# A change to a kernel

A Trainium2 kernel in Tile. Each change is traced through the code before it is run; then its result is given, and at the end why.

## The inputs

From the reference program:

~~~python
kernel_name = 'mk_gnn_preln_d1_gnn_r8_4a04e2'
_drawn_inputs = setup_inputs
def setup_inputs(seed: int=0):
    np.random.seed(seed)
    _w = jnp.asarray
    def _rec_inputs():
        import jax
        import jax.numpy as jnp
        _gk = jax.random.key(seed)
        x = -0.0003713 + 1 * jax.random.normal(jax.random.fold_in(_gk, 1), (12500, 128), jnp.float32)
        src = jax.random.randint(jax.random.fold_in(_gk, 2), (200000,), 0, 12500, jnp.int32)
        dst = jnp.minimum((12500 * jax.random.uniform(jax.random.fold_in(_gk, 3), (200000,)) ** 2.0).astype(jnp.int32), 99999)
        _o = jnp.argsort(dst, stable=True)
        src = src[_o]
        dst = dst[_o]
        edge_type_4 = jax.random.randint(jax.random.fold_in(_gk, 12), (200000,), 0, 4, jnp.int32)
        return (x, src, dst, edge_type_4)
    x, src, dst, edge_type_4 = _rec_inputs()
    def _L0_gnn_setup():
        import jax, jax.numpy as jnp
        import numpy as np
        N_NODES = 12500
        N_EDGES = 75000
        IN_FEATS = 128
        OUT_FEATS = 128
        N_ETYPES = 4
        key = jax.random.key(seed)
        k_x, k_ei, k_et, k_w, k_b = jax.random.split(key, 5)
        x = jax.random.normal(k_x, (N_NODES, IN_FEATS), dtype=jnp.float32)
        edge_index = jax.random.randint(k_ei, (2, N_EDGES), 0, N_NODES, dtype=jnp.int64)
        edge_types = jax.random.randint(k_et, (N_EDGES,), 0, N_ETYPES, dtype=jnp.int64)
        W = jax.random.normal(k_w, (N_ETYPES, IN_FEATS, OUT_FEATS), dtype=jnp.float32) * (1.0 / np.sqrt(IN_FEATS))
        b = jax.random.normal(k_b, (N_ETYPES, OUT_FEATS), dtype=jnp.float32) * 0.01
        return {'x': x, 'edge_index': edge_index, 'edge_types': edge_types, 'W': W, 'b': b}
    _L0_gnn_all = _L0_gnn_setup()
    _L0_gnn_in = {k: v for k, v in _L0_gnn_all.items() if k in ('W', 'b')}
    del _L0_gnn_all
    return {'x': x, 'src': src, 'dst': dst, 'edge_type_4': edge_type_4, 'L0_gnn_W': _L0_gnn_in['W'], 'L0_gnn_b': _L0_gnn_in['b']}
def setup_inputs(seed=0):
    import zlib
    import numpy as np
    out = dict(_drawn_inputs(seed))
    spreads = {}
    factors = {'L0_gnn_b': 2.754}
    for name, (base, spread) in spreads.items():
        noise = np.random.default_rng([zlib.crc32(name.encode()), seed]).standard_normal(out[name].shape)
        drawn = base * np.exp(spread * noise) if base else spread * noise
        out[name] = jnp.asarray(drawn.astype(out[name].dtype))
    for name, factor in factors.items():
        out[name] = (out[name] * factor).astype(out[name].dtype)
    return out
~~~

## The kernel

This version passes the check below. Parts that the changes do not touch are left out, as marked.

~~~python
from contextlib import ExitStack
import concourse.bass as bass
import concourse.tile as tile
from concourse import mybir
from concourse._compat import with_exitstack
from concourse.masks import make_identity
F32 = mybir.dt.float32
BF16 = mybir.dt.bfloat16
F16 = mybir.dt.float16
F8 = mybir.dt.float8e4
I32 = mybir.dt.int32
U16 = mybir.dt.uint16
AF = mybir.ActivationFunctionType
ALU = mybir.AluOpType
AX = mybir.AxisListType
PSUM = bass.MemoryType.PSUM
DRAM = bass.MemoryType.DRAM
DVE = mybir.EngineType.DVE
P = 128
EPS = 1e-5
XG = 8
G = 16
SG = 4
WIN = 32
LEAD = 2
ROOM = 6
C0 = 496
VBMAX = 112
MANY = 16
HB = 4
# ... lines 31 to 37 stand in the diff
    ctx: ExitStack,
    tc: tile.TileContext,
    x: bass.AP,
    src: bass.AP,
    dst: bass.AP,
    etype: bass.AP,
    w: bass.AP,
    b: bass.AP,
    out: bass.AP,
):
    nc = tc.nc
    N, D = x.shape
    E = src.shape[0]
    NT, _, DO = w.shape
    assert D == P and DO == P
    NW = -(-N // P)
    T = -(-E // P)
    TB = -(-T // P)
    NFULL = E // P
    REST = E - NFULL * P
    D3 = 3 * D
    N3 = 3 * NT
    assert NT * WIN == P
    DENSE = -(-C0 // P)
    E0 = C0 * P
    TM = T - C0
    BM = -(-TM // P)
    assert C0 % 16 == 0 and C0 <= NFULL
    q = E0 / E
    ND = int(N * q**2 + 5 * 2 * q * N * (q * (1 - q) / E) ** 0.5) // 8 * 8 + 8
    caps = []
    for d in range(ND):
        many = E * (((d + 1) / N) ** 0.5 - (d / N) ** 0.5)
        caps.append(max(1, -(-int(many + 6 * many**0.5) // P)))
    levels = [sum(c > k for c in caps) for k in range(max(caps))]
    starts_of = [sum(levels[:k]) for k in range(len(levels) + 1)]
    NS = starts_of[-1]
    ends_in = [12, 8, 4, 3]
    FULL = (TM - sum(ends_in)) // G
    def window_of(c):
        m = min((c - C0) // G, FULL)
        end = (C0 + (m + 1) * G if m < FULL else T) * P / E
        a_node = E * ((end**2 + 1 / N) ** 0.5 - end)
        return next((n for n in range(8, WIN, 2) if (n - 1) * a_node > P + 5 * P**0.5), WIN)
    NDT = -(-ND // P)
    PAIRS = next(
# ... lines 84 to 91 left out
    VB = VBMAX
# ... lines 93 to 103 left out
    def slots_of(u):
        if u[0] is not None and u[0][0] == 0 and u[0][1] >= PAIRS:
            return [(u[0][1], None)]
        got = []
        for v, by in zip(u, (1.0, 256.0)):
# ... lines 109 to 120 left out
    def rows_of(j):
        return min(P, N - j * P)
    def load_nodes(t, j0, j1):
        n = j1 - j0
        if j1 <= NL:
            nc.sync.dma_start(t[:, :n, :], bass.AP(x.tensor, x.offset + j0 * D, [[NW * D, P], [D, n], [1, D]]))
        else:
            rows = x[: (P - 1) * NW, :].rearrange("(p j) d -> p j d", j=NW)
            nc.sync.dma_start(t[: P - 16, :n, :], rows[: P - 16, j0:j1, :])
            nc.sync.dma_start(t[P - 16 : P - 1, :n, :], rows[P - 16 :, j0:j1, :])
            nc.sync.dma_start(t[P - 1 :, :n, :], x[:n, :].rearrange("(p j) d -> p j d", p=1))
    def edge_rows(t, a, c0, c1, rest):
        full = min(c1, NFULL)
        nb = (full - c0) // P
        left = full - c0 - nb * P
        if left or full < c1:
            nc.vector.memset(t[:, nb, :], rest)
            if left:
                rows = a[(c0 + nb * P) * P : full * P].rearrange("(p e) -> p e", e=P)
                even = left // 16 * 16
                for p0, p1 in ((0, even), (even, left)):
                    if p1 > p0:
                        nc.sync.dma_start(t[p0:p1, nb, :], rows[p0:p1])
            if full < c1 and REST:
                nc.sync.dma_start(t[left : left + 1, nb, :REST], a[NFULL * P :].rearrange("(p e) -> p e", p=1))
        if nb:
            nc.sync.dma_start(
                t[:, :nb, :], a[c0 * P : (c0 + nb * P) * P].rearrange("(b p e) -> p b e", p=P, e=P)
            )
    const = ctx.enter_context(tc.tile_pool(name="const", bufs=1))
    dram = ctx.enter_context(tc.tile_pool(name="dram", bufs=1, space=DRAM))
    htab = dram.tile([P * NW, D3], BF16, name="htab")
    sums = dram.tile([NW * P + 2 * P, DO], F32, name="sums")
    srcT = const.tile([P, TURN, P], I32, name="srcT")
    keyT = const.tile([P, TURN, P], F32, name="keyT")
    brow = const.tile([1, TM], I32, name="brow")
    head = const.tile([P, BM], F32, name="head")
    ring = const.tile([P, RING + WIN], F32, name="ring")
    acc = const.tile([P, NDT * P], F32, name="acc")
    wsb = const.tile([P, NT, DO], F32, name="wsb")
    b12 = const.tile([N3, DO], BF16, name="b12")
# ... lines 162 to 168 stand in the diff
    s_ps = mid.enter_context(tc.tile_pool(name="s_ps", bufs=2, space=PSUM))
    y_ps = mid.enter_context(tc.tile_pool(name="y_ps", bufs=1, space=PSUM))
    a_ps = mid.enter_context(tc.tile_pool(name="a_ps", bufs=1, space=PSUM))
    early = ExitStack()
    whats = ExitStack()
    wpool = whats.enter_context(tc.tile_pool(name="what", bufs=1))
    prep = early.enter_context(tc.tile_pool(name="prep", bufs=1))
    npool = early.enter_context(tc.tile_pool(name="nodes", bufs=2))
    aheads = early.enter_context(tc.tile_pool(name="aheads", bufs=4))
    ident = const.tile([P, P], F32, name="ident")
    make_identity(nc, ident)
    ends = const.tile([P, BM, 2], F32, name="ends")
    row_i = const.tile([P, BM], I32, name="row_i")
    nc.gpsimd.iota(row_i, pattern=[[P, BM]], base=0, channel_multiplier=1)
    rowf = const.tile([P, BM], F32, name="rowf")
    nc.vector.tensor_copy(rowf, row_i)
    span = const.tile([P, BM], F32, name="span")
    more = const.tile([P, BM], F32, name="more")
    nc.vector.memset(span, float(window_of(C0)))
    for m in range(G, TM, G):
        wider = window_of(C0 + m) - window_of(C0 + m - G)
        if wider:
            nc.vector.tensor_scalar(more, rowf, m - 0.5, float(wider), ALU.is_gt, ALU.mult)
            nc.vector.tensor_add(span, span, more)
    QB = max(2, DENSE)
    def prep_edges(m0, m1, prep, QB):
        n = m1 - m0
        c0, c1 = C0 + m0 * P, min(C0 + m1 * P, T)
        si = prep.tile([P, QB, P], I32, name="si")
        edge_rows(si, src, c0, c1, 0)
        ty = prep.tile([P, QB, P], I32, name="ty")
        edge_rows(ty, etype, c0, c1, NT)
        di = prep.tile([P, QB, P], I32, name="di")
        edge_rows(di, dst, c0, c1, N - 1)
        if c1 > NFULL and REST:
            r = (NFULL - c0) % P
            nc.sync.dma_start(
                di[r : r + 1, n - 1, REST:], dst[E - (P - REST) :].rearrange("(p e) -> p e", p=1)
            )
        sf = prep.tile([P, QB, P], F32, name="sf")
        nc.vector.tensor_copy(sf[:, :n], si[:, :n])
        pg = x_ps.tile([P, QB, P], F32, name="pt")
        for q in range(n):
            nc.tensor.transpose(pg[:, q, :], sf[:, q, :], ident)
        nc.scalar.copy(srcT[:, m0 % TURN : m0 % TURN + n, :], pg[:, :n, :])
        nc.vector.tensor_copy(head[:, m0:m1], di[:, :n, 0])
        rel = prep.tile([P, QB, P], F32, name="si")
        for q in range(n):
            nc.vector.tensor_scalar(rel[:, q, :], di[:, q, :], head[:, m0 + q : m0 + q + 1], None, ALU.subtract)
        key = prep.tile([P, QB, P], F32, name="sf")
        for q in range(n):
            nc.vector.scalar_tensor_tensor(
                key[:, q, :], ty[:, q, :], span[:, m0 + q : m0 + q + 1], rel[:, q, :], op0=ALU.mult, op1=ALU.add
            )
        pk = x_ps.tile([P, QB, P], F32, name="pt")
        for q in range(n):
            nc.tensor.transpose(pk[:, q, :], key[:, q, :], ident)
        nc.scalar.copy(keyT[:, m0 % TURN : m0 % TURN + n, :], pk[:, :n, :])
# ... lines 227 to 232 stand in the diff
    prep_edges(0, 1, prep, QB)
    first1 = const.tile([P, DENSE], F32, name="first1")
    what = wpool.tile([P, 3, DENSE, P], F16, name="what")
    def prep_dense():
        si = prep.tile([P, QB, P], I32, name="si")
        edge_rows(si, src, 0, C0, 0)
        ty = prep.tile([P, QB, P], I32, name="ty")
        edge_rows(ty, etype, 0, C0, 0)
        di = prep.tile([P, QB, P], I32, name="di")
        edge_rows(di, dst, 0, C0, -1)
        n = slice(0, DENSE)
        nc.vector.tensor_single_scalar(first1, di[:, n, 0], 1.0, op=ALU.add)
        if C0 % P:
            nc.vector.tensor_scalar(
                first1[:, DENSE - 1 :], first1[:, DENSE - 1 :], past[:, 0:1], None, ALU.add
            )
        nc.vector.tensor_scalar(what[:, 0], di[:, n], 1.0, 2047.0, ALU.add, ALU.min)
        lo = prep.tile([P, QB, P], I32, name="sf")
        nc.vector.tensor_single_scalar(lo[:, n], si[:, n], float(-(-(1 << 16) // NW)), op=ALU.mult)
        nc.vector.tensor_single_scalar(lo[:, n], lo[:, n], 16, op=ALU.arith_shift_right)
        bk = prep.tile([P, QB, P], F32, name="rel")
        nc.vector.scalar_tensor_tensor(bk[:, n], lo[:, n], float(-NW), si[:, n], op0=ALU.mult, op1=ALU.add)
        over = prep.tile([P, QB, P], F32, name="key")
        nc.vector.tensor_single_scalar(over[:, n], bk[:, n], -0.5, op=ALU.is_lt)
        nc.vector.tensor_sub(what[:, 1], lo[:, n], over[:, n])
        nc.vector.scalar_tensor_tensor(bk[:, n], over[:, n], float(NW), bk[:, n], op0=ALU.mult, op1=ALU.add)
        nc.vector.tensor_scalar(over[:, n], ty[:, n], 1.0, float(P), ALU.add, ALU.mult)
        nc.vector.scalar_tensor_tensor(
            what[:, 2], bk[:, n], float(NT * P), over[:, n], op0=ALU.mult, op1=ALU.add
        )
    iota_i = prep.tile([P, P], I32, name="iota_i")
    nc.gpsimd.iota(iota_i, pattern=[[1, P]], base=0, channel_multiplier=0)
    iota_b = const.tile([P, P], BF16, name="iota_b")
    nc.vector.tensor_copy(iota_b, iota_i)
    iota_d = prep.tile([P, NB], I32, name="iota_d", bufs=1)
    nc.gpsimd.iota(iota_d, pattern=[[1, NB]], base=1, channel_multiplier=0)
    cidx_i = const.tile([P, DENSE], I32, name="cidx_i")
# ... lines 270 to 299 left out
    def stats(xt, n, r, what, tag):
# ... lines 301 to 309 left out
        nc.vector.scalar_tensor_tensor(
            var[:r, :n], var[:r, :n], 0.25 * D, var[:r, :n], op0=ALU.mult, op1=ALU.mult
        )
        nc.vector.tensor_tensor(var[:r, :n], var[:r, :n], sums2[:r, :n, 1], ALU.add)
        nc.scalar.activation(rstd[:r, :n], var[:r, :n], AF.Sqrt, bias=eps[:r], scale=1.0 / D)
        nc.vector.reciprocal(rstd[:r, :n], rstd[:r, :n])
        nc.vector.scalar_tensor_tensor(
            nmr[:r, :n], sums2[:r, :n, 0], -0.5, rstd[:r, :n], op0=ALU.mult, op1=ALU.mult
        )
        return rstd, nmr
    def normalize(xt, h, n, r, of):
        rstd, nmr = of
        for k in range(n):
            nc.scalar.activation(h(k), xt(k), AF.Relu, bias=nmr[:r, k : k + 1], scale=rstd[:r, k : k + 1])
    seen_x = {}
    def look(j0, j1, r):
        xt = npool.tile([P, XG, D], F32, name="xt", bufs=10)
        load_nodes(xt, j0, j1)
        seen_x[j0] = xt, stats(lambda k: xt[:r, k, :], j1 - j0, r, aheads, "t")
    tabling = []
    def table(j0, j1, r):
        n = j1 - j0
        xt, of = seen_x.pop(j0)
        h = npool.tile([P, XG, D], F32, name="h")
        h3 = npool.tile([P, XG, 3, D], BF16, name="h3")
        normalize(lambda k: xt[:r, k, :], lambda k: h[:r, k, :], n, r, of)
        nc.scalar.copy(h3[:r, :n, 0, :], h[:r, :n, :])
        yield True
        nc.vector.tensor_sub(h[:r, :n, :], h[:r, :n, :], h3[:r, :n, 0, :])
        nc.scalar.copy(h3[:r, :n, 1, :], h[:r, :n, :])
        yield True
        nc.vector.tensor_sub(h3[:r, :n, 2, :], h[:r, :n, :], h3[:r, :n, 1, :])
        nc.sync.dma_start(
            htab.rearrange("(p j) f -> p j f", j=NW)[:, j0:j1, :], h3[:, :n].rearrange("p j c d -> p j (c d)")
        )
    def table_steps():
        for t in list(tabling):
            if next(t, None) is None:
                tabling.remove(t)
    tables = []
    for j0, j1 in ((0, NL), (NL, NW)):
        for j in range(j0, j1, XG):
# ... lines 352 to 383 stand in the diff
        for t in range(NT):
            nc.tensor.matmul(
                pc[t * CG : (t + 1) * CG, :g, :], three, ohv[:, :g, t, :], start=True, stop=True, tile_position=(0, t * CG)
            )
        cnt = spool.tile([P, G * WIN], BF16, name="cnt")[:, : G * win].rearrange("p (g n) -> p g n", g=G)
        nc.scalar.copy(cnt[:, :g], pc[:, :g])
        for i0 in range(0, g, SG):
            i1 = min(i0 + SG, g)
# ... lines 392 to 422 stand in the diff
        xt = outp.tile([P, OT, D], F32, name="xo")
        if nf:
            nc.sync.dma_start(xt[:, :nf, :], x[j0 * P : (j0 + nf) * P, :].rearrange("(j p) d -> p j d", p=P))
        if j0 + nf < j1:
            r = rows_of(j1 - 1)
            nc.sync.dma_start(xt[:r, nf, :], x[(j1 - 1) * P :, :])
        return xt
    def leave(j0, j1, of, c0):
        nf = min(j1, N // P) - j0
        xt = seen_out.pop(j0) if j0 in seen_out else fetch(j0, j1)
        pt = x_ps.tile([P, OT, DO], F32, name="pt")
        for j in range(j0, j1):
# ... lines 435 to 460 stand in the diff
        jb = min(ja + OT, NW, (ja * P // RING + 1) * RING // P)
        flushes.append((ja, jb, 0))
    assert NDT * P <= RING - 512
    def due(jb):
        q = (min(jb * P, N) / N) ** 0.5
        return T * q + 2 + ROOM * (q * (1 - q) * E) ** 0.5 / P - C0
    flushes = [(ja, jb, due(jb)) for ja, jb, _ in flushes]
    r = TM - sum(ends_in) - FULL * G
    sizes = [G] * FULL + ([r] if r else []) + ends_in
    starts = [sum(sizes[:i]) for i in range(len(sizes))]
    final = len(sizes) - 1
    goes = [
        next((i for i in [*range(1, FULL), final - 1] if starts[i] + sizes[i] >= c), final)
        for ja, _, c in flushes
    ]
    bad = const.tile([P, 5], F32, name="bad")
    def check_chunks():
# ... lines 478 to 480 left out
        for (ja, jb, _), i in zip(flushes, goes):
            if starts[i] + sizes[i] < TM:
                nc.vector.tensor_scalar(
                    step, rowf, starts[i] + sizes[i] - 0.5, (jb - ja) * float(P), ALU.is_gt, ALU.mult
# ... lines 485 to 487 left out
        nc.vector.tensor_sub(low, head, low)
        nc.vector.tensor_reduce(hi[:, 0:1], ends[:, :, 0], AX.X, ALU.max)
        nc.vector.tensor_reduce(hi[:, 1:2], ends[:, :, 1], AX.X, ALU.min)
        nc.vector.tensor_reduce(hi[:, 2:3], low, AX.X, ALU.min)
        nc.vector.tensor_reduce(hi[:, 3:4], low, AX.X, ALU.max)
        nc.vector.tensor_single_scalar(bad[:, 0:1], hi[:, 0:1], -0.5, op=ALU.is_gt)
        nc.vector.tensor_single_scalar(bad[:, 1:3], hi[:, 1:3], -0.5, op=ALU.is_lt)
        nc.vector.tensor_single_scalar(bad[:, 3:4], hi[:, 3:4], RING - WIN + 0.5, op=ALU.is_gt)
    def check_all():
        nc.vector.tensor_single_scalar(bad[:, 4:5], most, MANY + 0.5, op=ALU.is_gt)
        many = const.tile([P, 3], F32, name="many")
        nc.vector.tensor_reduce(many[:, 0:1], bad, AX.X, ALU.add)
        nc.vector.tensor_copy(many[:, 1:2], seen)
        nc.vector.tensor_copy(many[:, 2:3], held)
        pb = x_ps.tile([P, 3], F32, name="pt")
# ... lines 503 to 518 left out
    def make_slots(dix):
        pieces = lambda n: [(a, min(a + 512, n)) for a in range(0, n, 512)]
        d1 = dix.tile([P, NS], F16, name="d1")
# ... lines 522 to 528 left out
        def one_hots(of, by, op, a, z):
            got = []
# ... lines 531 to 535 left out
        def first_chunk(a, z):
            below = one_hots(d1, first1, ALU.is_gt, a, z)
            yield True
            pq = x_ps.tile([P, 512], F32, name="pt")
# ... lines 540 to 543 left out
            yield True
            nc.vector.tensor_scalar(qa[:, a:z], pq[:, : z - a], -1.0, 0.0, ALU.add, ALU.max)
        yield from pipelined(first_chunk(a, z) for a, z in pieces(ND))
        d = 0
        while d < ND:
            e = d
            while e < ND and caps[e] == caps[d]:
                e += 1
            nc.vector.tensor_scalar(nth[:, d:e], d1[:, d:e], 0.0, float(caps[d]), ALU.mult, ALU.add)
            d = e
        nc.vector.tensor_add(nth, nth, qa[:, :ND])
        for k, n in enumerate(levels[1:], 1):
            s = slice(starts_of[k], starts_of[k] + n)
            nc.vector.tensor_single_scalar(qa[:, s], qa[:, :n], float(k), op=ALU.add)
            nc.vector.tensor_copy(d1[:, s], d1[:, :n])
        yield True
        def pick_out(q, a, z, before):
            n = z - a
            sels = one_hots(q, cidx, ALU.is_equal, a, z)
            yield True
            pd = x_ps.tile([P, 512], F32, name="pt")
            pv = x_ps.tile([P, 512], F32, name="pt")
            for j in range(DENSE):
                nc.tensor.matmul(pd[:, :n], what[:, 0, j, :], sels[j][:, :n], start=(j == 0), stop=(j == DENSE - 1))
            for j in range(DENSE):
                for v in (1, 2):
                    nc.tensor.matmul(
                        pv[:, :n],
                        what[:, v, j, :],
                        sels[j][:, :n],
                        start=(j == 0 and v == 1),
                        stop=(j == DENSE - 1 and v == 2),
# ... lines 576 to 582 stand in the diff
            else:
                nc.vector.tensor_mul(packed[:, a:z], pv[:, :n], mask[:, :n])
        jobs = []
        for a, z in pieces(NS):
            jobs.append(pick_out(qa, a, z, False))
            if a < ND:
                jobs.append(pick_out(nth, a, min(z, ND), True))
        yield from pipelined(jobs)
        def unpack(a, z):
# ... lines 592 to 598 stand in the diff
            nc.vector.tensor_single_scalar(hk[:, :n], hk[:, :n], NT - 1, op=ALU.bitwise_and)
            ohs = []
# ... lines 601 to 607 stand in the diff
            yield True
            pn = x_ps.tile([N3, 512], F32, name="pt")
            for t in range(NT):
                nc.tensor.matmul(pn[:, :n], pick_a[:, t, :], ohs[t][:, :n], start=(t == 0), stop=(t == NT - 1))
            nc.scalar.copy(cnt12[:, a:z], pn[:, :n])
        for a, z in pieces(NS):
            yield from unpack(a, z)
            yield True
        one, two = slice(PAIRS, ND, 2), slice(PAIRS + 1, ND, 2)
        nc.vector.tensor_scalar(byT, hkT[:, two], 0.5, 255.0, ALU.is_gt, ALU.mult)
        nc.vector.tensor_single_scalar(byT, byT, 1.0, op=ALU.add)
        for of in (loT, hkT):
            nc.vector.tensor_tensor(of[:, one], of[:, one], of[:, two], ALU.add)
        nc.vector.memset(seen, 0.0)
        nc.vector.tensor_reduce(seen[:N3], cnt12, AX.X, ALU.add)
        for a, z in pieces(ND):
            pn = x_ps.tile([P, 512], F32, name="pt")
            todo = [k for k, n in enumerate(levels) if n > a]
            for k in todo:
                n = min(levels[k], z) - a
                nc.tensor.matmul(
# ... lines 629 to 631 left out
                    start=(k == todo[0]),
                    stop=(k == todo[-1]),
                )
            yield True
            nc.vector.tensor_tensor(acc[:, a:z], acc[:, a:z], pn[:, : z - a], ALU.add)
    def count(vs, counts):
        todo = []
        for i, u in enumerate(units(vs)):
            of = slots_of(u)
            todo += [(i, c, by, n == 0, n == len(of) - 1) for n, (c, by) in enumerate(of)]
        both = sdp.tile([P, VB // 2], F32, name="both", bufs=2)
        for s0 in range(0, len(todo), OB):
            part = todo[s0 : s0 + OB]
            o1 = ohp.tile([P, OB, P], BF16, name="o1")
            o2 = ohp.tile([P, OB, NB], BF16, name="o2")
            for k, (i, s, by, first, last) in enumerate(part):
# ... lines 648 to 654 left out
            for k, (i, s, by, first, last) in enumerate(part):
                if first:
                    pb = x_ps.tile([P, NB], F32, name="pt")
# ... lines 658 to 665 left out
                yield (s0 + k + 1) / len(todo)
        n = len(vs) // 2
        bi = sdp.tile([P, VB // 2], I32, name="bi")
        nc.vector.tensor_copy(bi[:, :n], both[:, :n])
        bb = sdp.tile([P, 2, VB // 2], I32, name="bb")
        nc.vector.tensor_single_scalar(bb[:, 0, :n], bi[:, :n], 255, op=ALU.bitwise_and)
        nc.vector.tensor_single_scalar(bb[:, 1, :n], bi[:, :n], 8, op=ALU.arith_shift_right)
        bf = sdp.tile([P, 2, VB // 2], F32, name="bf")
        nc.vector.tensor_copy(bf[:, :, :n], bb[:, :, :n])
        top = sdp.tile([P, 2], F32, name="top")
        nc.vector.tensor_reduce(top[:, 0:1], bf[:, :, :n], AX.XY, ALU.max)
        nc.vector.tensor_reduce(top[:, 1:2], bf[:, :, :n], AX.XY, ALU.add)
        nc.vector.tensor_max(most, most, top[:, 0:1])
        nc.vector.tensor_add(held, held, top[:, 1:2])
    def multiply(vs, counts):
        nv = len(vs)
        counts = counts.bitcast(F8)
        pa = a_ps.tile([P, VB * NT], F32, name="pa")
        for j0 in range(0, NW, HB):
            j1 = min(j0 + HB, NW)
            hs = hsp.tile([P, HB, D3], BF16, name="hs")
            nc.sync.dma_start(hs[:, : j1 - j0, :], htab.rearrange("(p j) f -> p j f", j=NW)[:, j0:j1, :])
            for j in range(j0, j1):
                for c in range(3):
                    nc.tensor.matmul(
                        pa[:, : nv * NT],
                        hs[:, j - j0, c * D : (c + 1) * D],
                        counts[:, j, : nv * NT],
                        start=(j == 0 and c == 0),
                        stop=(j == NW - 1 and c == 2),
                    )
            if j1 < NW:
                yield j1 / NW
        sd = sdp.tile([P, VB // 2, NT, 2], F32, name="sd")
# ... lines 700 to 706 stand in the diff
        while i < nv:
            if vs[i] is None:
                i += 1
                continue
            k, d = vs[i]
            n = next((m for m in range(1, nv - i) if vs[i + m] != (k, d + m)), nv - i)
            nc.vector.tensor_tensor(acc[:, d : d + n], acc[:, d : d + n], py[:, i : i + n], ALU.add)
            i += n
        yield 1.0
    def columns(gi):
        K = NT * window_of(C0 + starts[gi])
        return sizes[gi] * (3 * max(64, K) + 5 * K)
    def pace(gi, part):
        last = FULL - 1
        if gi >= last:
            return 2.0
        own = [columns(i) for i in range(LEAD, last)]
        a_group = (dense_columns() + sum(own)) / len(own)
        n = gi - LEAD
        if n < 0:
            return 0.0
        return ((n + part) * a_group - sum(own[:n]) - part * own[n]) / dense_columns()
    def dense_columns():
        return NSLOTS * float(NB) + sum(len(vs) for vs in batches) * NW * 3.0 * NT
    def dense_work():
# ... lines 732 to 736 left out
        before = None
        for vs in batches + [None]:
            steps = {}
            now = None
            if vs:
                now = vs, dense.tile([P, NW, VB // 2 * NT], U16, name="counts")
                steps[count(*now)] = sum(len(slots_of(u)) for u in units(vs)) * (a_slot if before else alone_slot)
            if before:
                steps[multiply(*before)] = len(before[0]) * a_node
            done = {st: 0.0 for st in steps}
            while done:
                st = min(done, key=done.get)
                part = next(st, None)
# ... lines 750 to 758 left out
    held = const.tile([P, 1], F32, name="held")
    for t in (most, held):
        nc.vector.memset(t, 0.0)
    slots = mid.enter_context(tc.tile_pool(name="slots", bufs=1, side="right"))
    loT = slots.tile([P, NS], F32, name="loT")
    hkT = slots.tile([P, NS], F32, name="hkT")
    byT = slots.tile([P, (ND - PAIRS) // 2], F32, name="byT")
    building = ExitStack()
    dix = building.enter_context(tc.tile_pool(name="dix", bufs=1, side="right"))
    to_slots = make_slots(dix)
    work = None
    dense_out = False
    checked = False
    spent = 0.0
# ... lines 773 to 779 left out
    with nc.allow_non_contiguous_dma(reason="one element per chunk"):
# ... lines 781 to 793 left out
    while tabling:
        table_steps()
    prep_dense()
    for t in (ring, acc):
        nc.scalar.copy(t, zero.to_broadcast(list(t.shape)))
    for m in range(0, TM, TM // 2 + 1):
        part = brow[:, m : min(m + TM // 2 + 1, TM)]
        over = prep.tile([1, TM // 2 + 1], I32, name="over")[:, : part.shape[1]]
        nc.vector.tensor_single_scalar(over, part, RING.bit_length() - 1, op=ALU.arith_shift_right)
        nc.vector.scalar_tensor_tensor(part, over, -float(RING), part, op0=ALU.mult, op1=ALU.add)
        nc.vector.tensor_scalar(part, part, 0.0, float(RING - 1), ALU.max, ALU.min)
    part12 = prep.tile([N3, 3], F32, name="part12")
    nc.vector.tensor_reduce(part12, ident[:N3, :N3].rearrange("p (c t) -> p c t", c=3), AX.X, ALU.add)
    bs = prep.tile([N3, DO], F32, name="bs")
    for c in range(3):
        bh = prep.tile([N3, DO], BF16, name="bh")
        nc.vector.tensor_copy(bh, bf)
        if c == 0:
            nc.vector.tensor_scalar(bs, bh, part12[:, 0:1], None, ALU.mult)
        else:
            nc.vector.scalar_tensor_tensor(bs, bh, part12[:, c : c + 1], bs, op0=ALU.mult, op1=ALU.add)
# ... lines 815 to 819 left out
        for c in range(3):
            k = c * NT + t
            nc.sync.dma_start(b128[t * CG + c : t * CG + c + 1, :], b12[k : k + 1, :])
    for _ in to_slots:
        pass
    prep_edges(1, 3, prep, QB)
    early.close()
    building.close()
    whats.close()
    outp = mid.enter_context(tc.tile_pool(name="outp", bufs=2))
    later = mid.enter_context(tc.tile_pool(name="later", bufs=1))
    counting = mid.enter_context(ExitStack())
    dense = counting.enter_context(tc.tile_pool(name="dense", bufs=2))
    sdp = counting.enter_context(tc.tile_pool(name="sdp", bufs=1))
# ... lines 834 to 854 stand in the diff
            counting.close()
            leaves = [(ja, min(ja + OT, NDT)) for ja in range(0, NDT, OT)]
            late = [(ja, jb) for (ja, jb, _), i in zip(flushes, goes) if i >= gi]
# ... lines 858 to 881 stand in the diff
    with tc.If(rv > 0):
        with tc.tile_pool(name="slow", bufs=1) as slow, tc.tile_pool(name="slow_ps", bufs=1, space=PSUM) as slow_ps:
            zero = slow.tile([P, DO], F32, name="zero")
            nc.vector.memset(zero, 0.0)
            for j in range(NW + 2):
                nc.sync.dma_start(sums[j * P : (j + 1) * P, :], zero)
            bsb = slow.tile([P, NT, DO], F32, name="bsb")
            nc.sync.dma_start(bsb.rearrange("p t o -> p (t o)"), b.rearrange("t o -> (t o)").partition_broadcast(P))
            part_i = slow.tile([P, 1], I32, name="part_i")
            nc.gpsimd.iota(part_i, pattern=[[0, 1]], base=NW * P + P, channel_multiplier=1)
            part_f = slow.tile([P, 1], F32, name="part_f")
            nc.vector.tensor_copy(part_f, part_i)
            before = slow.tile([P, P], F32, name="before")
            nc.gpsimd.affine_select(
# ... lines 896 to 900 left out
            for of, to, rest in ((src, srcS, 0), (dst, dstT, 0), (etype, typT, NT)):
                for q in range(TB):
                    ei = slow.tile([P, 1, P], I32, name="ei")
                    edge_rows(ei, of, q * P, min((q + 1) * P, T), rest)
                    ef = slow.tile([P, P], F32, name="ef")
                    nc.vector.tensor_copy(ef, ei[:, 0, :])
                    pq = slow_ps.tile([P, P], F32, name="pd")
                    nc.tensor.transpose(pq, ef, ident)
                    nc.vector.tensor_copy(to[:, q, :], pq)
# ... lines 910 to 912 left out
            with tc.For_i(0, T, 1) as t:
                d1 = slow.tile([P, 1], F32, name="d1")
                nc.vector.tensor_copy(d1, dstf[:, bass.ds(t, 1)])
                g1 = slow.tile([P, 1], I32, name="g1")
                nc.vector.tensor_copy(g1, srcs[:, bass.ds(t, 1)])
                tf = slow.tile([P, 1], F32, name="tf")
                nc.vector.tensor_copy(tf, typf[:, bass.ds(t, 1)])
                h3 = slow.tile([P, D3], BF16, name="h3")
                nc.gpsimd.indirect_dma_start(
# ... lines 922 to 926 left out
                pd = slow_ps.tile([P, P], F32, name="pd")
# ... lines 928 to 934 left out
                mm = slow.tile([P, DO], F32, name="mm")
# ... lines 936 to 940 left out
                row = slow.tile([P, 1], I32, name="row")
                nc.vector.tensor_copy(row, d1)
                got = slow.tile([P, DO], F32, name="got")
# ... lines 944 to 946 left out
                pe = slow_ps.tile([P, P], F32, name="pd")
# ... lines 948 to 950 left out
                later = slow.tile([P, P], F32, name="later")
# ... lines 952 to 959 left out
                to = slow.tile([P, 1], I32, name="to")
# ... lines 961 to 971 left out
                xo = slow.tile([P, D], F32, name="xo")
# ... lines 973 to 976 left out
def kernel(**inputs):
# ... lines 978 to 982 left out
    for name in _INS:
        a = _np.ascontiguousarray(inputs[name])
        arrays[f"in_{name}_dram"] = a
        args.append(
            nc.dram_tensor(f"in_{name}_dram", a.shape, mybir.dt.from_np(a.dtype), kind="ExternalInput").ap()
        )
    shape = inputs["x"].shape
    args.append(nc.dram_tensor("out_0_dram", shape, F32, kind="ExternalOutput").ap())
# ... lines 991 to 994 left out
~~~

## The check

Each version is built for the chip and then run in the instruction-level simulator with its race detector on. The run must end, and the outputs must be finite and agree with the reference within bounds. A version can fail by a data race, a semaphore race, a deadlock, NaN or inf, wrong values, a read of memory that it has not written, or a refusal by the build. The simulator fills memory that was never written with NaN and refuses most reads of bytes that still belong to an earlier tile. Tile gives a tile its slot at its first write; tiles of one tag take their slots in the order in which the code first writes them, while other ready work may be reordered; a deadlock over slots is found when the kernel is built.

## Change 1, to the kernel above

~~~diff
--- before.py
+++ after.py
@@ -31,7 +31,8 @@
 OB = 4
 RING = 2048
 OT = 4
-HG = 4
+HG = 2
+SOON = 12
 TURN = 4
 @with_exitstack
 def kernel_body(
@@ -162,7 +163,7 @@
     b128 = const.tile([P, DO], BF16, name="b128")
     flag = const.tile([P, 1], I32, name="flag")
     mid = ExitStack()
-    hpool = mid.enter_context(tc.tile_pool(name="rows", bufs=10))
+    hpool = mid.enter_context(tc.tile_pool(name="rows", bufs=20))
     opool = mid.enter_context(tc.tile_pool(name="onehots", bufs=2))
     spool = mid.enter_context(tc.tile_pool(name="typed", bufs=2))
     x_ps = mid.enter_context(tc.tile_pool(name="x_ps", bufs=4, space=PSUM))
@@ -227,6 +228,36 @@
         nc.vector.tensor_reduce(ends[:, m0:m1, 0], rel[:, :n], AX.X, ALU.max)
         nc.vector.tensor_sub(ends[:, m0:m1, 0], ends[:, m0:m1, 0], span[:, m0:m1])
         nc.vector.tensor_reduce(ends[:, m0:m1, 1], rel[:, :n], AX.X, ALU.min)
+    def prep_steps(m, prep):
+        c0, c1 = C0 + m * P, min(C0 + (m + 1) * P, T)
+        got = []
+        for name, of, rest in (("si", src, 0), ("ty", etype, NT), ("di", dst, N - 1)):
+            t = prep.tile([P, 1, P], I32, name=name)
+            edge_rows(t, of, c0, c1, rest)
+            got.append(t)
+        si, ty, di = got
+        if c1 > NFULL and REST:
+            r = (NFULL - c0) % P
+            nc.sync.dma_start(di[r : r + 1, 0, REST:], dst[E - (P - REST) :].rearrange("(p e) -> p e", p=1))
+        yield 0
+        sf = prep.tile([P, 1, P], F32, name="sf")
+        nc.vector.tensor_copy(sf, si)
+        nc.vector.tensor_copy(head[:, m : m + 1], di[:, :, 0])
+        rel = prep.tile([P, 1, P], F32, name="si")
+        nc.vector.tensor_scalar(rel[:, 0, :], di[:, 0, :], head[:, m : m + 1], None, ALU.subtract)
+        key = prep.tile([P, 1, P], F32, name="di")
+        nc.vector.scalar_tensor_tensor(
+            key[:, 0, :], ty[:, 0, :], span[:, m : m + 1], rel[:, 0, :], op0=ALU.mult, op1=ALU.add
+        )
+        nc.vector.tensor_reduce(ends[:, m : m + 1, 0], rel, AX.X, ALU.max)
+        nc.vector.tensor_sub(ends[:, m : m + 1, 0], ends[:, m : m + 1, 0], span[:, m : m + 1])
+        nc.vector.tensor_reduce(ends[:, m : m + 1, 1], rel, AX.X, ALU.min)
+        yield 1
+        pg = x_ps.tile([P, 2, P], F32, name="pt")
+        nc.tensor.transpose(pg[:, 0, :], sf[:, 0, :], ident)
+        nc.tensor.transpose(pg[:, 1, :], key[:, 0, :], ident)
+        nc.scalar.copy(srcT[:, m % TURN, :], pg[:, 0, :])
+        nc.scalar.copy(keyT[:, m % TURN, :], pg[:, 1, :])
     warm = const.tile([1, 1], F32, name="warm")
     nc.vector.memset(warm, 0.0)
     nc.scalar.copy(warm, warm)
@@ -352,32 +383,42 @@
             tables.append((j, min(j + XG, j1), P))
     srcf = srcT.rearrange("p b e -> p (b e)")
     keyf = keyT.rearrange("p b e -> p (b e)")
+    marks = []
+    gates = []
     def gather(t0, g):
         got = []
         for h0 in range(0, g, HG):
             hm = hpool.tile([P, HG * D3], BF16, name="hm")
             for i in range(h0, min(h0 + HG, g)):
-                nc.gpsimd.indirect_dma_start(
+                at = (t0 + i) % (TURN * P)
+                one = nc.gpsimd.indirect_dma_start(
                     out=hm[:, (i - h0) * D3 : (i - h0 + 1) * D3],
                     out_offset=None,
                     in_=htab,
-                    in_offset=bass.IndirectOffsetOnAxis(ap=srcf[:, (t0 + i) % (TURN * P) : (t0 + i) % (TURN * P) + 1], axis=0),
+                    in_offset=bass.IndirectOffsetOnAxis(ap=srcf[:, at : at + 1], axis=0),
                 )
+                if i == h0 and gates and t0 + i >= SOON:
+                    tc.add_manual_dep(
+                        one.ins,
+                        gates.pop(0).name,
+                        mybir.DependencyInfo(mybir.DependencyClass.Sync, mybir.DependencyReason.DATA),
+                        reason="the first rows come while the slots are made, not ahead of them",
+                    )
             got.append(hm)
         return lambda i, c: got[i // HG][:, (i % HG * 3 + c) * D : (i % HG * 3 + c + 1) * D]
-    waiting = []
+    KM = NT * window_of(T - 1)
+    def one_hots_of(t0, g):
+        K = NT * window_of(C0 + t0)
+        oh = opool.tile([P, G, KM], BF16, name="oh")[:, :, :K]
+        def make(i):
+            at = (t0 + i) % (TURN * P)
+            nc.vector.tensor_scalar(oh[:, i, :], iota_b[:, :K], keyf[:, at : at + 1], None, ALU.is_equal)
+        return oh, [lambda i=i: make(i) for i in range(g)]
+    adds = []
     flushing = []
-    KM = NT * window_of(T - 1)
-    def sum_up(t0, g, rows, last):
+    def sum_up(t0, g, rows, oh, last):
         win = window_of(C0 + t0)
         K = NT * win
-        while waiting:
-            waiting.pop()()
-        oh = opool.tile([P, G, KM], BF16, name="oh")[:, :, :K]
-        for i in range(g):
-            nc.vector.tensor_scalar(
-                oh[:, i, :], iota_b[:, :K], keyf[:, (t0 + i) % (TURN * P) : (t0 + i) % (TURN * P) + 1], None, ALU.is_equal
-            )
         sb = spool.tile([P, G * KM], F32, name="sb")[:, : G * K].rearrange("p (g t n) -> p g t n", g=G, t=NT)
         ohv = oh.rearrange("p g (t n) -> p g t n", t=NT)
         pc = s_ps.tile([P, G * WIN], F32, name="ps")[:, : G * win].rearrange("p (g n) -> p g n", g=G)
@@ -392,31 +433,30 @@
             ps = s_ps.tile([P, SG, P], F32, name="ps")[:, :, :K]
             for i in range(i0, i1):
                 for c in range(3):
-                    mm = nc.tensor.matmul(ps[:, i - i0, :], rows(i, c), oh[:, i, :], start=(c == 0), stop=(c == 2))
+                    nc.tensor.matmul(ps[:, i - i0, :], rows(i, c), oh[:, i, :], start=(c == 0), stop=(c == 2))
+                if i % HG and i + 1 < i1:
+                    yield (i + 1) / g
             nc.scalar.copy(sb[:, i0:i1].rearrange("p g t n -> p g (t n)"), ps[:, : i1 - i0, :])
-            yield i1 / g, mm.ins
-        while flushing:
-            put_out(*flushing.pop(0))
+            yield i1 / g
         py = (x_ps.tile([P, G * WIN], F32, name="pt") if last else y_ps.tile([P, G * WIN], F32, name="py"))[:, : G * win].rearrange("p (g n) -> p g n", g=G)
         nc.tensor.matmul(py[:, :g, :], b128, cnt[:, :g, :], start=True, stop=False)
         for t in range(NT):
-            mm = nc.tensor.matmul(py[:, :g, :], wsb[:, t, :], sb[:, :g, t, :], start=False, stop=(t == NT - 1))
-        def add_up():
-            _, at = nc.values_load_multi_w_load_instructions(
-                brow[0:1, t0 : t0 + g],
-                engines=[DVE],
-                min_val=0,
-                max_val=RING - 1,
-                skip_runtime_bounds_check_because="the row is clamped to this range on the chip",
-            )
-            for i in range(g):
-                to = ring[:, bass.ds(at[i], win)]
-                nc.vector.tensor_tensor(to, to, py[:, i, :], ALU.add)
-        if t0 + g == TM:
-            waiting.append(add_up)
-        else:
-            add_up()
-        yield 1, mm.ins
+            nc.tensor.matmul(py[:, :g, :], wsb[:, t, :], sb[:, :g, t, :], start=False, stop=(t == NT - 1))
+        at = []
+        def add(i):
+            if not at:
+                at.extend(
+                    nc.values_load_multi_w_load_instructions(
+                        brow[0:1, t0 : t0 + g],
+                        engines=[DVE],
+                        min_val=0,
+                        max_val=RING - 1,
+                        skip_runtime_bounds_check_because="the row is clamped to this range on the chip",
+                    )[1]
+                )
+            to = ring[:, bass.ds(at[i], win)]
+            nc.vector.tensor_tensor(to, to, py[:, i, :], ALU.add)
+        adds.extend(lambda i=i: add(i) for i in range(g))
     seen_out = {}
     def fetch(j0, j1):
         nf = min(j1, N // P) - j0
@@ -435,26 +475,28 @@
             r = rows_of(j)
             k = c0 + (j - j0) * P
             nc.tensor.transpose(pt[:r, j - j0, :], of[:, k : k + r], ident)
-        for r, a0, a1 in ((P, 0, nf), (rows_of(j1 - 1), nf, j1 - j0)):
-            if a1 > a0:
-                nc.vector.tensor_add(xt[:r, a0:a1, :], pt[:r, a0:a1, :], xt[:r, a0:a1, :])
-        if nf:
-            nc.sync.dma_start(out[j0 * P : (j0 + nf) * P, :].rearrange("(j p) d -> p j d", p=P), xt[:, :nf, :])
-        if j0 + nf < j1:
-            nc.sync.dma_start(out[(j1 - 1) * P :, :], xt[: rows_of(j1 - 1), nf, :])
+        def rest():
+            for r, a0, a1 in ((P, 0, nf), (rows_of(j1 - 1), nf, j1 - j0)):
+                if a1 > a0:
+                    nc.vector.tensor_add(xt[:r, a0:a1, :], pt[:r, a0:a1, :], xt[:r, a0:a1, :])
+            if nf:
+                nc.sync.dma_start(out[j0 * P : (j0 + nf) * P, :].rearrange("(j p) d -> p j d", p=P), xt[:, :nf, :])
+            if j0 + nf < j1:
+                nc.sync.dma_start(out[(j1 - 1) * P :, :], xt[: rows_of(j1 - 1), nf, :])
+        return rest
     def put_out(j0, j1, again):
         c0 = j0 * P % RING
         n = (j1 - j0) * P
-        if j0 == 0:
-            nc.vector.tensor_tensor(acc, acc, ring[:, :n], ALU.add)
-        else:
-            leave(j0, j1, ring, c0)
-        if again:
-            nc.vector.memset(ring[:, c0 : c0 + n], 0.0)
-        if c0 + n == RING:
-            nc.vector.tensor_tensor(ring[:, :WIN], ring[:, :WIN], ring[:, RING:], ALU.add)
+        rest = leave(j0, j1, ring, c0) if j0 else lambda: nc.vector.tensor_tensor(acc, acc, ring[:, :n], ALU.add)
+        def end():
+            rest()
             if again:
-                nc.vector.memset(ring[:, RING:], 0.0)
+                nc.vector.memset(ring[:, c0 : c0 + n], 0.0)
+            if c0 + n == RING:
+                nc.vector.tensor_tensor(ring[:, :WIN], ring[:, :WIN], ring[:, RING:], ALU.add)
+                if again:
+                    nc.vector.memset(ring[:, RING:], 0.0)
+        return end
     flushes = [(0, NDT, 0)]
     while flushes[-1][1] < NW:
         ja = flushes[-1][1]
@@ -576,7 +618,7 @@
                     )
             yield True
             mask = dix.tile([P, 512], F32, name="mask")
-            nc.vector.tensor_tensor(mask[:, :n], pd[:, :n], d1[:, a:z], ALU.is_equal)
+            marks.append(nc.vector.tensor_tensor(mask[:, :n], pd[:, :n], d1[:, a:z], ALU.is_equal).ins)
             if before:
                 nc.vector.tensor_mul(mask[:, :n], pv[:, :n], mask[:, :n])
                 nc.vector.tensor_add(packed[:, a:z], packed[:, a:z], mask[:, :n])
@@ -592,7 +634,7 @@
             n = z - a
             hk = dix.tile([P, 512], I32, name="hk")
             nc.vector.tensor_single_scalar(hk[:, :n], packed[:, a:z], 7, op=ALU.arith_shift_right)
-            nc.vector.tensor_copy(hkT[:, a:z], hk[:, :n])
+            marks.append(nc.vector.tensor_copy(hkT[:, a:z], hk[:, :n]).ins)
             nc.vector.scalar_tensor_tensor(
                 loT[:, a:z], hkT[:, a:z], float(-P), packed[:, a:z], op0=ALU.mult, op1=ALU.add
             )
@@ -601,7 +643,7 @@
             for t in range(NT):
                 is_t = dix.tile([P, 512], BF16, name="sel", bufs=2 * DENSE)
                 if t < NT - 1:
-                    nc.vector.tensor_single_scalar(is_t[:, :n], hk[:, :n], t + 1.0, op=ALU.is_equal)
+                    marks.append(nc.vector.tensor_single_scalar(is_t[:, :n], hk[:, :n], t + 1.0, op=ALU.is_equal).ins)
                 else:
                     nc.vector.tensor_single_scalar(is_t[:, :n], hkT[:, a:z], 0.5, op=ALU.is_gt)
                 ohs.append(is_t)
@@ -700,7 +742,7 @@
         nc.scalar.activation(
             sd[:, : nv // 2].rearrange("p v t m -> p (v t m)"), pa[:, : nv * NT], AF.Copy, scale=512.0
         )
-        py = y_ps.tile([P, VB], F32, name="py")
+        py = x_ps.tile([P, VB], F32, name="pt")
         for t in range(NT):
             nc.tensor.matmul(py[:, :nv].rearrange("p (v m) -> p v m", m=2), wsb[:, t, :], sd[:, : nv // 2, t, :], start=(t == 0), stop=(t == NT - 1))
         i = 0
@@ -834,21 +876,47 @@
     ohp = counting.enter_context(tc.tile_pool(name="ohp", bufs=2))
     hsp = counting.enter_context(tc.tile_pool(name="hsp", bufs=4))
     work = dense_work()
+    n = 20 - SOON // HG
+    gates.extend(marks[i * len(marks) // n] for i in range(n))
+    steps = []
+    ending = []
+    leaving = []
+    rows = gather(0, G)
+    oh, made = one_hots_of(0, G)
+    for m in made:
+        m()
+    ordered = ExitStack()
+    ordered.enter_context(tc.manual_schedule(engines={mybir.EngineType.PE, DVE, mybir.EngineType.Activation}))
     for gi, (t0, g) in enumerate(zip(starts, sizes)):
-        rows = gather(t0, g)
         q = (t0 + 8 * G) // P
         if (t0 + 8 * G) % P < G and 3 <= q < BM:
-            prep_edges(q, q + 1, later, 1)
-        behind = ExitStack()
-        if gi >= FULL:
-            behind.enter_context(tc.issue_after(mm))
-        for part, mm in sum_up(t0, g, rows, gi >= FULL):
-            with tc.issue_after(mm):
-                while work and spent < pace(gi, part):
-                    spent = next(work, None)
-                    if spent is None:
-                        work = None
-        behind.close()
+            steps = [prep_steps(q, later)]
+        side = ending + adds
+        ending, adds[:] = [], []
+        now = rows, oh
+        if steps:
+            side.append(lambda of=steps[0]: next(of, None))
+        if gi < final:
+            rows = gather(starts[gi + 1], sizes[gi + 1])
+            oh, made = one_hots_of(starts[gi + 1], sizes[gi + 1])
+            side += made
+        if flushing:
+            for of in flushing:
+                side.append(lambda of=of: ending.append(put_out(*of)))
+            flushing.clear()
+        todo = len(side)
+        parts = -(-g // HG)
+        for j, part in enumerate(sum_up(t0, g, *now, gi >= FULL)):
+            while work and spent < pace(gi, part):
+                spent = next(work, None)
+                if spent is None:
+                    work = None
+            while side and len(side) > todo * (parts - 1 - j) // parts:
+                side.pop(0)()
+            for _ in range(2):
+                if leaving:
+                    leaving.pop(0)()
+        assert not side
         if work is None and not dense_out:
             dense_out = True
             assert goes[0] < gi
@@ -858,24 +926,33 @@
             outp = mid.enter_context(tc.tile_pool(name="outs", bufs=len(leaves + late)))
             for ja, jb in leaves + late:
                 seen_out[ja] = fetch(ja, jb)
+            second = []
             for ja, jb in leaves:
-                leave(ja, jb, acc, ja * P)
+                leaving.append(lambda ja=ja, jb=jb: second.append(leave(ja, jb, acc, ja * P)))
+                if len(leaving) > 1:
+                    leaving.append(lambda: second.pop(0)())
+            leaving.append(lambda: second.pop(0)())
         for (ja, jb, _), i in zip(flushes, goes):
             if i == gi < final - 1:
                 flushing.append((ja, jb, True))
         if gi == final:
+            for l in leaving:
+                l()
+            assert not ending and not flushing
             for ahead in (True, False):
                 for (ja, jb, _), i in zip(flushes, goes):
                     if i >= final - 1 and (i < final) == ahead:
-                        put_out(ja, jb, False)
-                while waiting:
-                    waiting.pop()()
+                        put_out(ja, jb, False)()
+                for add in adds:
+                    add()
+                adds.clear()
         if gi == FULL - 3:
             assert q == BM - 1
             check_chunks()
         if dense_out and not checked:
             checked = True
             check_all()
+    ordered.close()
     assert dense_out and checked
     mid.close()
     rv = nc.values_load(flag[0:1, 0:1], min_val=0, max_val=1)
~~~

### Trace

1. The hunks, in order.
 - `HG` goes from 4 to 2, and `SOON = 12` is new.
 - `rows` pool: bufs 10 to 20.
 - New generator `prep_steps`: tags si, ty, di, sf, and one x_ps "pt"; it writes head, ends, srcT, keyT.
 - `gather` takes gates. One-hots move to `one_hots_of` (tag oh, 2 slots). Ring adds become deferred closures in `adds`.
 - `leave` and `put_out` are split into transposes and a returned remainder.
 - `marks` collects DVE instructions of the slot making.
 - `multiply` takes its py from x_ps "pt" in place of y_ps.
 - The main loop has a `side` list, a `leaving` list and `manual_schedule` for PE, DVE and Activation; `issue_after` goes.

2. Constants. T = 1563, NFULL = 1562, REST = 64, TM = 1067, BM = 9, FULL = 65, r = 0, so sizes are 65 of 16, then 12, 8, 4, 3, and final = 68. ND = 1304, NDT = 11, NW = 98.

3. Rows pool. Before: 10 x 4 x 384 x 2 = 30720 B; now 20 x 2 x 384 x 2 = 30720 B. A group takes 8 tiles, and two live groups take 16 of 20. Gathering group gi+1 while gi multiplies needs at most tiles of gi-2 back, whose matmuls were written earlier. The size-3 group makes tiles for i = 0,1 and 2; `got[i // HG]` indexes both.

4. Do the yields match `parts`? For g = 16, each SG block yields at its second i and at its end: 8 yields, and `-(-16 // 2)` = 8. For 12, 8, 4: 6, 4, 2. For g = 3: i = 1 yields because 2 < 3, then the block end: 2 and 2. At j = parts-1 the threshold is 0, so `side` empties and the assert holds.

5. Is py (y_ps, one buffer) free in time? Group gi's adds enter `side` in gi+1 and are all written before the last `next` of `sum_up(gi+1)` writes the new py. `side = ending + adds` copies before `adds[:] = []`, so nothing is lost. DVE reads py, then PE rewrites it, in program order. `multiply` no longer competes for that bank.

6. One-hots. `made` for gi+1 is written during gi while gi's oh is read; the slot needed belongs to gi-1, whose matmuls precede. All are written before `sum_up(gi+1)` reads them, since `side` drains. Group 0's are made before the loop.

7. Ring order. A flush listed after gi has its transposes at the end of gi+1's `side`, after gi's adds. Its `end` leads gi+2's `side`, ahead of gi+1's adds. So transposes, `rest`, memset and fold all sit between adds of gi and adds of gi+1, as before. Flush 0 has due 40.5, thus i = 2: its add to acc leads group 4.

8. Can two flushes overlap so that the fold comes late? Rows 11..15 have due 128.8, i = 8; 15..16 has due about 149, i = 9; 16..20 has about 224, i = 13. The i = 8 end leads group 10, and the i = 9 transposes close group 10. The i = 9 fold leads group 11, before group 14's transposes. Near the end: 84..88 at 62, 88..92 at 64, 92..96 at 67, 96..98 at 68. The fold of 92..96 runs in the final block, before the final adds and the last put_out. `assert not ending and not flushing`: flush 64 ends in 66, so it holds.

9. prep_steps. q = 3 starts at t0 = 256 (gi 16), finishing in gi 18; chunk 384 is gathered in gi 23. q = 8 starts at gi 56, finishes in 58, is used from gi 63. Slot q % 4 of srcT was last used by chunk q-4, finished long before. For q = 8, c0 = 1520, nb = 0, left = 42: `memset(t[:, nb, :], rest)` covers the tile, then 42 rows and row 42's first 64; di's 64: are filled. Nothing unwritten is converted. `rel` in tag si comes after `tensor_copy(sf, si)`; `key` in tag di comes after di's two reads. Both waits point backward. At gi = 62, q = 1120 // 128 = 8 = BM-1, and head and ends are complete.

10. New deadlock route: x_ps "pt", 4 slots, with in-order PE, DVE and ACT. A leave's pt is held from the end of gi+1's side to the first pop in gi+2. Between come count's pb's: roughly 12 batches of 56 units over 62 groups, about 11 units a group, so one or two per part. The leave pt, an open pb, and a pg or py opened and closed inside one step make three live. At gi = 64 the drain (`return 2.0`) runs before flush 62's `rest`, but pace(63, 1.0) is already 1.0, so almost no work remains. Lines 658-665 and the weights at 732-736 are left out, so the exact count stays open.

11. Tail. After dense_out, three leaves queue as L0, L1, R0, L2, R1, R2: at most two pt's live. Group 65 has 6 parts, so they finish by its third; then flush 64's pt and py65 are two, and both are released in group 66's side before py66 is written. At final: py68 and one leave pt. `outs` has one buffer per fetched tile, and each key is popped once.

12. Gates. pick_out gives 6 marks, unpack 3 x 4 = 12: 18 marks over n = 20-6 = 14 gates. They fall on h0 = 12, 14 of group 0, all 8 of group 1, 4 of group 2: exactly the first 20 slots. Each marked DVE instruction is traced earlier and depends on no gathered row, so a Sync edge either way forms no visible cycle.

13. DVE registers: `at` is loaded at the first add of a group and its 16 adds finish inside the same side, before the next load. Legal operands: `pg` is 2 x 512 B, in one bank, transposes from SBUF, read by ScalarE; the Trainium skill's PSUM page says GpSimd and DMA cannot touch PSUM, and neither does here.

14. No fault was found. The riskiest new access is the leave pt held across groups with in-order engines; `side = ending + adds`, which puts the release first, closes it together with the small number of pb's per part. The unprinted semantics of `manual_schedule` leave a residue of deadlock risk. The forecast is a pass.

Verdict before the run: it passes the check (chance of passing: 80 in 100).

### Result

The version passed the check. It also gave the right result on a Trainium2 chip.

## Why change 1 passed

A near version deadlocked:

~~~text
DeadlockException: Deadlock detected!
Tile ty_9997 (needed by I-9998, InstDMACopy from kernel.py::148) is waiting for a slot of tag 'ty' (without tag= or offset=, a tile's tag is its name) of pool 'later' (bufs=1); all of that tag's slots are held by ty_7020.
Tile xo_9733 (needed by I-9734, InstDMACopy from kernel.py::465) is waiting for a slot of tag 'xo' (without tag= or offset=, a tile's tag is its name) of pool 'outp' (bufs=2); all of that tag's slots are held by xo_6427, xo_8281.
[cut]
~~~

From that version to this one:

~~~diff
--- before.py
+++ after.py
@@ -743,5 +743,5 @@
             sd[:, : nv // 2].rearrange("p v t m -> p (v t m)"), pa[:, : nv * NT], AF.Copy, scale=512.0
         )
-        py = y_ps.tile([P, VB], F32, name="py")
+        py = x_ps.tile([P, VB], F32, name="pt")
         for t in range(NT):
             nc.tensor.matmul(py[:, :nv].rearrange("p (v m) -> p v m", m=2), wsb[:, t, :], sd[:, : nv // 2, t, :], start=(t == 0), stop=(t == NT - 1))
~~~

The easiest place to break is `y_ps`, which has one buffer. `adds.extend(lambda i=i: add(i) for i in range(g))` now leaves a group's `py` unread until the next group's `side` runs. In that loop `while work` comes before `side.pop(0)()`.

With 32 entries in `side`, the 16 adds are popped only by trip j = 3. If `multiply` ends in trips 0 to 3 and takes `y_ps`, its `py` needs a slot held by a tile whose remaining adds are written later. Its own `acc` add precedes them on DVE. With the written order kept under `manual_schedule`, neither can go. This chain is read from the code; the definition of `manual_schedule` is not printed.

`py = x_ps.tile([P, VB], F32, name="pt")` removes the conflict: `y_ps` serves only `sum_up`, whose `side` is empty before its next `py`.

The near version differs in that line alone and deadlocked. The shown message names `ty` of `later` and `xo` of `outp`, and not `py`. Both slots are freed only after DVE work: the key computation reads `ty`, and the add in `rest()` precedes the store of `xo`. They are likely consequences of a stalled DVE; the cut part may name `py`.

The trace in hindsight. The forecast was right. Step 5 decided it: the adds drain before the new `py`, and "multiply no longer competes for that bank".

Step 12 is false in "exactly the first 20 slots": 2 + 8 + 4 = 14 gates, on row tiles 7 to 20. Step 3 is false in "needs at most tiles of gi-2 back": with 8 tiles of gi and 8 of gi+1 live, 4 of the 20 slots are left, so the last four tiles of gi+1 also need tiles of gi-1 back. Those matmuls were written earlier too, so its conclusion stands. Step 14 ranks "the leave pt held across groups" as riskiest; the near run points to the `py` slot of step 5.

Step 10 rested on left-out lines for the `pb` count and batches, and "three live" was a guess. Step 14 left the semantics of `manual_schedule` open. The pass settles that this build finds no deadlock over `pt`, and the right result on the chip agrees. The other recounted figures, such as 18 marks and dues of 40.5, 128.8, 149 and 224, hold.

To carry over. When reads of a single-buffer PSUM tile are deferred into the next trip while engine order is fixed, list every other writer of that tag and check that none can be written before the last deferred read.
